# A change to a kernel

A Trainium2 kernel in raw Bass. Each change is traced through the code before it is run; then its result is given, and at the end why.

## The inputs

From the reference program:

~~~python
kernel_name = 'mk_dlrm_tower_d1_rec_r8_6dd591'
~~~

The reference program's inputs, by name, type and shape:

~~~text
dense_ctx: float32 [2048, 16]
ids: int32 [2048, 39]
tbl_0: float32 [1000, 16]
tbl_1: float32 [1000, 16]
tbl_2: float32 [1250, 16]
tbl_3: float32 [125000, 16]
tbl_4: float32 [1250, 16]
tbl_5: float32 [1000, 16]
tbl_6: float32 [1250, 16]
tbl_7: float32 [1000, 16]
tbl_8: float32 [12500, 16]
tbl_9: float32 [1000, 16]
tbl_10: float32 [1000, 16]
tbl_11: float32 [1250, 16]
tbl_12: float32 [12500, 16]
tbl_13: float32 [1250, 16]
tbl_14: float32 [1000, 16]
tbl_15: float32 [12500, 16]
tbl_16: float32 [125000, 16]
tbl_17: float32 [125000, 16]
tbl_18: float32 [12500, 16]
tbl_19: float32 [12500, 16]
tbl_20: float32 [125000, 16]
tbl_21: float32 [125000, 16]
tbl_22: float32 [1000, 16]
tbl_23: float32 [12500, 16]
tbl_24: float32 [12500, 16]
tbl_25: float32 [125000, 16]
tbl_26: float32 [125000, 16]
tbl_27: float32 [12500, 16]
tbl_28: float32 [125000, 16]
tbl_29: float32 [1250, 16]
tbl_30: float32 [12500, 16]
tbl_31: float32 [12500, 16]
tbl_32: float32 [1000, 16]
tbl_33: float32 [1000, 16]
tbl_34: float32 [125000, 16]
tbl_35: float32 [12500, 16]
tbl_36: float32 [125000, 16]
tbl_37: float32 [1250, 16]
tbl_38: float32 [125000, 16]
W_top1: float32 [208, 512]
b_top1: float32 [512]
W_top2: float32 [512, 256]
b_top2: float32 [256]
W_top3: float32 [256, 1]
L0_rec_W0: float32 [1521, 128]
L0_rec_W1: float32 [2496, 128]
~~~

## The kernel

This version passes the check below. Lines that stand in the diff are not repeated here, as marked.

~~~python
import concourse.bass as bass
from concourse import mybir
from contextlib import ExitStack
P = 128
B = 2048
F = 39
D = 16
L = 128
H = L // 2
TILES = B // P
HALVES = 2
UNITS = TILES * HALVES
DH = D // HALVES
C = DH * P
BANK = 512
SH = 3
ROWS0 = SH * F
PRODUCTS0 = ((0, 0), (1, 0), (0, 1), (1, 1), (0, 2), (1, 2), (0, 3))
STEPS0 = len(PRODUCTS0)
TURNED = 20
RING = SH * TURNED + ROWS0
# ... lines 22 to 35 stand in the diff
M1, M2 = 512, 256
K1, K2 = M1 // P, M2 // P
CH = B // BANK
DENSE = 16
FP = mybir.dt.float32
FR = mybir.dt.float32r
U32 = mybir.dt.uint32
# ... lines 43 to 55 stand in the diff
    ctx = ExitStack()
    with ctx:
        def sb(name, shape, dt=FP):
            return ctx.enter_context(nc.sbuf_tensor(name, shape, dt))
        def sem(name):
            return ctx.enter_context(nc.semaphore(name))
        x_rows = nc.dram_tensor("x_rows", [UNITS, RING, C], FP, kind="Internal").ap()
        h_rows = nc.dram_tensor("h_rows", [UNITS, H, C], FP, kind="Internal").ap()
        ident = sb("ident", [P, P])
# ... lines 65 to 103 stand in the diff
        b2 = small[:, K1:K1 + K2]
        wt3 = small[:, K1 + K2:K1 + 2 * K2]
        psA = ctx.enter_context(nc.psum_tensor("psA", [P, 2 * C], FP))
        psB = ctx.enter_context(nc.psum_tensor("psB", [P, 2 * C], FP))
        ids_loaded = sem("ids_loaded")
        ident_loaded = sem("ident_loaded")
        dense_loaded = sem("dense_loaded")
        w0_loaded = sem("w0_loaded")
        w0_made = sem("w0_made")
        w0_hi_made = sem("w0_hi_made")
        w0_lo_made = sem("w0_lo_made")
        w1_loaded = sem("w1_loaded")
        w1_raw_loaded = sem("w1_raw_loaded")
        w1_hi_made = sem("w1_hi_made")
        w1_lo_made = sem("w1_lo_made")
        small_loaded = sem("small_loaded")
        top_loaded = sem("top_loaded")
        gathered = [sem(f"gathered{n}") for n in range(2)]
        wrapped = sem("wrapped")
        spread = sem("spread")
        x_turned = sem("x_turned")
        x_kept = sem("x_kept")
        x_stored = [sem(f"x_stored{n}") for n in range(2)]
        base_a_loaded = [sem(f"base_a_loaded{n}") for n in range(2)]
        base_b_loaded = [sem(f"base_b_loaded{n}") for n in range(2)]
        more_loaded = [sem(f"more_loaded{n}") for n in range(NR)]
        lay_loaded = [sem(f"lay_loaded{n}") for n in range(NX)]
        hlay_loaded = [sem(f"hlay_loaded{n}") for n in range(NH)]
        z_made = sem("z_made")
        z_used = sem("z_used")
        z_hi_made = sem("z_hi_made")
        z_lo_made = sem("z_lo_made")
        relu0_done = sem("relu0_done")
        relu1_done = sem("relu1_done")
        h_stored = [sem(f"h_stored{n}") for n in range(2)]
        sum_step = sem("sum_step")
        sum0_done = sem("sum0_done")
        sum1_done = sem("sum1_done")
        top1_done = sem("top1_done")
        top1_kept = sem("top1_kept")
        top2_done = sem("top2_done")
        top2_kept = sem("top2_kept")
        top3_done = sem("top3_done")
        y_kept = sem("y_kept")
        y_stored = sem("y_stored")
        block = ctx.enter_context(nc.Block())
        @block.sync
        def _(sp):
# ... lines 152 to 184 stand in the diff
                if 0 < u < UNITS - 2:
                    load_bases(u + 2)
                    load_more(u + 2, 1)
                if u + 1 < UNITS:
                    load_lay(u + 1, 0)
                if 0 < u < UNITS - 2:
                    load_more(u + 2, 2)
                if u + 1 < UNITS:
                    load_lay(u + 1, 1)
                if 0 < u < UNITS - 2:
                    load_more(u + 2, 3)
                if u + 1 < UNITS:
                    for k in range(U):
                        load_hlay(u + 1, k)
                    load_lay(u + 1, 2)
                if u == 0:
                    load_bases(2)
                    for t in range(1, 4):
                        load_more(2, t)
            sp.dma_start(ids_all[:, :, :], ids.bitcast(U32)).then_inc(ids_loaded, 16)
            sp.dma_start(ident[:, :], ident_in).then_inc(ident_loaded, 16)
            sp.dma_start(w0_raw_a, w0_a).then_inc(w0_loaded, 16)
            sp.dma_start(w0_raw_b, w0_b).then_inc(w0_loaded, 16)
            sp.dma_start(w1_raw, w1_split).then_inc(w1_raw_loaded, 16)
            sp.dma_start(w1[:, :, :], w1_whole).then_inc(w1_loaded, 16)
            sp.dma_start(small[:, :], top_small).then_inc(small_loaded, 16)
            sp.dma_start(feat_d[0:H, :], dense_t).then_inc(dense_loaded, 16)
            load_bases(0)
            for t in range(1, 4):
                load_more(0, t)
            load_lay(0, 0)
            load_bases(1)
            for t in range(1, 4):
                load_more(1, t)
            for k in range(U):
                load_hlay(0, k)
            load_lay(0, 1)
            load_lay(0, 2)
# ... lines 223 to 230 stand in the diff
        @block.gpsimd
        def _(pool):
            pool.wait_ge(ids_loaded, 16)
            for t in range(TILES):
                if t >= 2:
                    pool.wait_ge(spread, 2 * t - 2)
                for f in range(F):
                    nc.gpsimd.indirect_dma_start(emb[t % 2][:, f * D:(f + 1) * D], None, tables[f],
                                                 bass.IndirectOffsetOnAxis(ids_all[:, t, f:f + 1], 0)).then_inc(gathered[t % 2], 16)
        @block.tensor
        def _(pe):
            def turn_x(u):
                pe.wait_ge(spread, u + 1)
                if u >= 2:
                    pe.wait_ge(relu0_done, u - 1)
# ... lines 246 to 303 stand in the diff
                    if c:
                        pe.wait_ge(top1_kept, (c - 1) * K1 + m + 1)
                    nc.tensor.matmul(psA[:, m * BANK:(m + 1) * BANK], wt1c[:, m * P:(m + 1) * P], feat_c[:, cs],
                                     start=True, stop=False)
                    nc.tensor.matmul(psA[:, m * BANK:(m + 1) * BANK], wt1d[:, m * P:(m + 1) * P], feat_d[:, cs],
                                     start=False, stop=True).then_inc(top1_done, 1)
            pe.wait_ge(top_loaded, 16)
            pe.wait_ge(small_loaded, 16)
            pe.wait_ge(dense_loaded, 16)
            pe.wait_ge(relu1_done, UNITS)
            pe.wait_ge(sum0_done, TILES)
            pe.wait_ge(sum1_done, TILES)
            top1(0)
            for c in range(CH):
                if c + 1 < CH:
                    top1(c + 1)
                for m in range(K2):
                    if c:
                        pe.wait_ge(top2_kept, (c - 1) * K2 + m + 1)
                    for k in range(K1):
                        pe.wait_ge(top1_kept, c * K1 + k + 1)
                        mm = nc.tensor.matmul(psB[:, m * BANK:(m + 1) * BANK], wt2[:, k, m * P:(m + 1) * P],
                                              hid1[c % 2][:, k, :], start=(k == 0), stop=(k == K1 - 1))
                    mm.then_inc(top2_done, 1)
                if c:
                    pe.wait_ge(y_kept, c)
                for k in range(K2):
                    pe.wait_ge(top2_kept, c * K2 + k + 1)
                    mm = nc.tensor.matmul(psB[0:1, K2 * BANK:(K2 + 1) * BANK], wt3[:, k:k + 1], hid2[c % 2][:, k, :],
                                          start=(k == 0), stop=(k == K2 - 1))
                mm.then_inc(top3_done, 1)
        @block.scalar
        def _(act):
            def wrap(t):
                act.wait_ge(gathered[t % 2], 16 * F * (t // 2) + 16 * F)
                nc.scalar.activation(emb[t % 2][:, F * D:], emb[t % 2][:, 0:(SH - 1) * D], ACT.Copy).then_inc(wrapped, 1)
            def spread_x(u):
                act.wait_ge(wrapped, u // 2 + 1)
                if u >= 2:
                    act.wait_ge(x_turned, u - 1)
                e = emb[u // 2 % 2][:, :]
                src = bass.AP(e.tensor, e.offset + DH * (u % 2), [list(e.ap[0]), [1, DH], [D, F], [D, SH]])
                dst = emb_spread[u % 2][:, :, :].rearrange("p d (f b) -> p d f b", f=F)
                nc.scalar.activation(dst, src, ACT.Copy).then_inc(spread, 1)
            def keep_x(u):
# ... lines 349 to 361 stand in the diff
                nc.scalar.activation(half(r0, u), half(psA, u), ACT.Relu).then_inc(relu0_done, 1)
# ... lines 363 to 396 stand in the diff
            spread_x(0)
# ... lines 398 to 405 stand in the diff
            act.wait_ge(w1_lo_made, 1)
            relu1(UNITS - 1)
            def top1_keep(c):
                for m in range(K1):
                    act.wait_ge(top1_done, c * K1 + m + 1)
                    if c >= 2:
                        act.wait_ge(top2_done, (c - 1) * K2)
                    nc.scalar.activation(hid1[c % 2][:, m, :], psA[:, m * BANK:(m + 1) * BANK], ACT.Relu,
                                         bias=b1[:, m:m + 1]).then_inc(top1_kept, 1)
            act.wait_ge(small_loaded, 16)
            top1_keep(0)
            for c in range(CH):
                if c + 1 < CH:
                    top1_keep(c + 1)
                for m in range(K2):
                    act.wait_ge(top2_done, c * K2 + m + 1)
                    if c >= 2:
                        act.wait_ge(top3_done, c - 1)
                    nc.scalar.activation(hid2[c % 2][:, m, :], psB[:, m * BANK:(m + 1) * BANK], ACT.Relu,
                                         bias=b2[:, m:m + 1]).then_inc(top2_kept, 1)
                act.wait_ge(top3_done, c + 1)
                nc.scalar.activation(y_row[:, c * BANK:(c + 1) * BANK], psB[0:1, K2 * BANK:(K2 + 1) * BANK],
# ... lines 428 to 477 stand in the diff
                    nc.vector.tensor_tensor(r[rows, 0:width], r[rows, 0:width], r[rows, width:2 * width],
                                            ALU.add).then_inc(sum_step, 1)
                    dve.wait_ge(sum_step, 3 * n + step + 1)
                    width //= 2
                nc.vector.tensor_tensor(out, r[rows, 0:width], r[rows, width:2 * width], ALU.add).then_inc(done, 1)
            def sum0(t):
                dve.wait_ge(relu0_done, 2 * t + 2)
                sum_over_d(r0, slice(H, P), 2 * t, feat_d[H:P, t * P:(t + 1) * P], sum0_done)
            def sum1(t):
# ... lines 487 to 514 stand in the diff
def kernel(**inputs):
    import numpy as np
    import concourse.bacc as bacc
    from concourse.bass_utils import run_bass_kernel_spmd
    nc = bacc.Bacc("TRN2", target_bir_lowering=False, num_devices=1)
    arrays = {}
    def given(name, value=None):
        a = np.ascontiguousarray(inputs[name] if value is None else value)
        arrays[f"in_{name}"] = a
        return nc.dram_tensor(f"in_{name}", a.shape, mybir.dt.from_np(a.dtype), kind="ExternalInput").ap()
    ids = np.asarray(inputs["ids"]).reshape(TILES, P, F).transpose(1, 0, 2)
    dense = np.zeros((H, B), np.float32)
    dense[0:DENSE] = np.asarray(inputs["dense_ctx"]).T
    W0 = np.asarray(inputs["L0_rec_W0"])
    w0_a = np.zeros((ROWS0, STEPS0, L), np.float32)
    w0_b = np.zeros((ROWS0, STEPS0, L), np.float32)
    for s, (c, t) in enumerate(PRODUCTS0):
        for p in range(ROWS0):
            i, b = divmod(p, SH)
            one, two = (i + TURNED * c) % F, (i + b + SH * t) % F
            if (c, t, b) != (1, 0, 0):
                w0_a[p, s] = W0[one * F + two]
                if one != two:
                    w0_b[p, s] = W0[two * F + one]
    W1 = np.asarray(inputs["L0_rec_W1"])
    w1 = np.zeros((P, STEPS1, L), np.float32)
    for s in range(STEPS1):
        v, k = divmod(s, U)
        for p in range(P):
            g, q = divmod(p, Q)
            if V * q + v < F:
                w1[p, s] = W1[(V * q + v) * H + U * g + k]
    W_top1 = np.asarray(inputs["W_top1"])
    top = np.zeros((P, 2 * C), np.float32)
    top[:, 0:M1] = W_top1[H:H + L]
    top[0:DENSE, M1:2 * M1] = W_top1[H + L:]
    top[H:P, M1:2 * M1] = W_top1[0:H]
    top[:, 2 * M1:] = np.asarray(inputs["W_top2"]).reshape(K1, P, M2).transpose(1, 0, 2).reshape(P, K1 * M2)
    small = np.concatenate([np.asarray(inputs["b_top1"]).reshape(K1, P).T, np.asarray(inputs["b_top2"]).reshape(K2, P).T,
# ... lines 554 to 560 stand in the diff
~~~

## The check

Each version is built for the chip and then run in the instruction-level simulator with its race detector on. The run must end, and the outputs must be finite and agree with the reference within bounds. A version can fail by a data race, a semaphore race, a deadlock, NaN or inf, wrong values, a read of memory that it has not written, or a refusal by the build. The simulator fills memory that was never written with NaN and refuses most reads of bytes that still belong to an earlier tile.

## Change 1, to the kernel above

~~~diff
--- before.py
+++ after.py
@@ -22,14 +22,15 @@
 Q, V = 8, 5
 G, U = 16, 4
 STEPS1 = U * V
-STEPS = STEPS0 + STEPS1
-SPLIT0 = (0, 3, 6)
-SPLIT1 = (1, 3, 6, 10, 11, 16, 17)
-WHOLE0 = tuple(s for s in range(STEPS0) if s not in SPLIT0)
-WHOLE1 = tuple(s for s in range(STEPS1) if s not in SPLIT1)
-AFTER = (0, 1, 2, 3, 4, 5, 6)
-NZ = 4
-NS = 2
+OPS0 = (STEPS0 + 1) // 2
+OPS1 = STEPS1 // 2
+OPS = OPS0 + OPS1
+SPLIT0 = (0,)
+SPLIT1 = (2, 3, 5, 8)
+SSTEP0 = (0, 1)
+SSTEP1 = tuple(2 * b + n for b in SPLIT1 for n in range(2))
+WSTEP1 = tuple(s for s in range(STEPS1) if s not in SSTEP1)
+NZ = 3
 NR = 4
 NX = 4
 NH = 8
@@ -43,13 +44,16 @@
 ALU = mybir.AluOpType
 ACT = mybir.ActivationFunctionType
 def turn_before(u):
-    return 14 if u == 0 else 2
-def at0(u, s):
-    return s if u == 0 else STEPS0 + STEPS * (u - 1) + AFTER[s] + 1 + s
-def at1(u, s):
-    return STEPS0 + STEPS * u + s + (sum(a < s for a in AFTER) if u < UNITS - 1 else 0)
-WHOLE_AT = sorted([at0(u, s) for u in range(UNITS) for s in WHOLE0] + [at1(u, s) for u in range(UNITS) for s in WHOLE1])
-SPLIT_AT = sorted([at0(u, s) for u in range(UNITS) for s in SPLIT0] + [at1(u, s) for u in range(UNITS) for s in SPLIT1])
+    return 7 if u == 0 else 1
+def at0(u, a):
+    return a if u == 0 else OPS0 + OPS * (u - 1) + 2 * a + 1
+def at1(u, b):
+    return OPS0 + OPS * u + b + (min(b, OPS0) if u < UNITS - 1 else 0)
+def steps0(a):
+    return range(2 * a, min(2 * a + 2, STEPS0))
+WHOLE_AT = sorted([at0(u, a) for u in range(UNITS) for a in range(OPS0) if a not in SPLIT0] +
+                  [at1(u, b) for u in range(UNITS) for b in range(OPS1) if b not in SPLIT1])
+SPLIT_AT = sorted([at0(u, a) for u in range(UNITS) for a in SPLIT0] + [at1(u, b) for u in range(UNITS) for b in SPLIT1])
 WHOLE_NO = {place: n for n, place in enumerate(WHOLE_AT)}
 SPLIT_NO = {place: n for n, place in enumerate(SPLIT_AT)}
 def tower(nc, ids, tables, ident_in, dense_t, w0_a, w0_b, w1_whole, w1_split, top, top_small, y):
@@ -65,39 +69,42 @@
         ids_all = sb("ids_all", [P, TILES, F], U32)
         emb = [sb(f"emb{n}", [P, (F + SH - 1) * D]) for n in range(2)]
         emb_spread = [sb(f"emb_spread{n}", [P, DH, ROWS0]) for n in range(2)]
-        base_a = sb("base_a", [P, 2 * C])
-        base_b = sb("base_b", [P, 2 * C])
+        bases = sb("bases", [P, 4 * C])
         x_ring = sb("x_ring", [P, 2 * C])
         x_more = sb("x_more", [P, NR * C])
         x_lay = [sb(f"x_lay{n}", [P, C]) for n in range(NX)]
-        h_lay = [sb(f"h_lay{n}", [P, C]) for n in range(NH)]
-        z = [sb(f"z{n}", [P, C]) for n in range(NZ)]
-        z_split = [sb(f"z_split{n}", [P, C]) for n in range(NS)]
-        z_hi = [sb(f"z_hi{n}", [P, C], FR) for n in range(NS)]
-        z_lo = [sb(f"z_lo{n}", [P, C], FR) for n in range(NS)]
+        h_lay = sb("h_lay", [P, NH * C])
+        z = [sb(f"z{n}", [P, 2 * C]) for n in range(NZ)]
+        z_split = sb("z_split", [P, 2 * C])
+        z_hi = sb("z_hi", [P, 2 * C], FR)
+        z_lo = sb("z_lo", [P, 2 * C], FR)
         r0 = sb("r0", [P, 2 * C])
         r1 = sb("r1", [P, 2 * C])
         w0 = sb("w0", [ROWS0, STEPS0, L])
-        w0_hi = sb("w0_hi", [ROWS0, len(SPLIT0), L], FR)
-        w0_lo = sb("w0_lo", [ROWS0, len(SPLIT0), L], FR)
-        w1 = sb("w1", [P, len(WHOLE1), L])
-        w1_hi = sb("w1_hi", [P, len(SPLIT1), L], FR)
-        w1_lo = sb("w1_lo", [P, len(SPLIT1), L], FR)
+        w0_hi = sb("w0_hi", [ROWS0, len(SSTEP0), L], FR)
+        w0_lo = sb("w0_lo", [ROWS0, len(SSTEP0), L], FR)
+        w1 = sb("w1", [P, len(WSTEP1), L])
+        w1_hi = sb("w1_hi", [P, len(SSTEP1), L], FR)
+        w1_lo = sb("w1_lo", [P, len(SSTEP1), L], FR)
         small = sb("small", [P, K1 + K2 + K2])
         feat_d = sb("feat_d", [P, B])
         feat_c = sb("feat_c", [P, B])
         def half(t, u):
             return t[:, (u % 2) * C:(u % 2 + 1) * C]
+        def base(u, c):
+            return bases[:, (u % 2 * 2 + c) * C:(u % 2 * 2 + c + 1) * C]
+        def hlay(u, k):
+            return h_lay[:, (u % 2 * U + k) * C:(u % 2 * U + k + 1) * C]
         def more(u, t):
             n = (3 * u + t - 1) % NR
             return x_more[:, n * C:(n + 1) * C]
         w0_raw_a = r0[0:ROWS0, 0:STEPS0 * L].rearrange("p (s l) -> p s l", s=STEPS0)
         w0_raw_b = r0[0:ROWS0, C:C + STEPS0 * L].rearrange("p (s l) -> p s l", s=STEPS0)
-        w1_raw = r1[:, 0:len(SPLIT1) * L].rearrange("p (s l) -> p s l", s=len(SPLIT1))
-        wt1c = base_a[:, 0:M1]
-        wt1d = base_a[:, M1:2 * M1]
-        wt2 = base_a[:, 2 * M1:2 * M1 + K1 * M2].rearrange("p (k n) -> p k n", k=K1)
-        hid1 = [base_b[:, :].rearrange("p (k c) -> p k c", k=K1), x_ring[:, :].rearrange("p (k c) -> p k c", k=K1)]
+        w1_raw = r1[:, 0:len(SSTEP1) * L].rearrange("p (s l) -> p s l", s=len(SSTEP1))
+        wt1c = bases[:, 0:M1]
+        wt1d = bases[:, M1:2 * M1]
+        wt2 = bases[:, 2 * M1:2 * M1 + K1 * M2].rearrange("p (k n) -> p k n", k=K1)
+        hid1 = [bases[:, 2 * C:4 * C].rearrange("p (k c) -> p k c", k=K1), x_ring[:, :].rearrange("p (k c) -> p k c", k=K1)]
         hid2 = [x_more[:, n * C:(n + 1) * C].rearrange("p (k c) -> p k c", k=K2) for n in range(2)]
         y_row = x_more[0:1, 2 * C:4 * C]
         b1 = small[:, 0:K1]
@@ -152,33 +159,30 @@
             def load_bases(u):
                 sp.wait_ge(x_stored[u % 2], 32 * (u // 2) + 32)
                 if u >= 2:
-                    sp.wait_ge(z_made, at0(u - 2, STEPS0 - 1) + 1)
+                    sp.wait_ge(z_made, at0(u - 2, OPS0 - 1) + 1)
                 a = x_rows[u, 0:ROWS0:SH, :].unsqueeze(1).to_broadcast([F, SH, C])
-                sp.dma_start(half(base_a, u)[0:ROWS0, :], a).then_inc(base_a_loaded[u % 2], 16)
+                sp.dma_start(base(u, 0)[0:ROWS0, :], a).then_inc(base_a_loaded[u % 2], 16)
                 b = x_rows[u, SH * TURNED:RING:SH, :].unsqueeze(1).to_broadcast([F, SH, C])
-                sp.dma_start(half(base_b, u)[0:ROWS0, :], b).then_inc(base_b_loaded[u % 2], 16)
+                sp.dma_start(base(u, 1)[0:ROWS0, :], b).then_inc(base_b_loaded[u % 2], 16)
             def load_more(u, t):
                 n = 3 * u + t - 1
                 if n >= NR:
                     pu, pt = divmod(n - NR, 3)
-                    last = max(s for s in range(STEPS0) if PRODUCTS0[s][1] == pt + 1)
-                    sp.wait_ge(z_made, at0(pu, last) + 1)
+                    sp.wait_ge(z_made, at0(pu, pt + 1) + 1)
                 sp.dma_start(more(u, t), x_rows[u, 3 * SH * t:3 * SH * t + P, :]).then_inc(more_loaded[n % NR], 16)
             def load_lay(u, v):
                 n = V * u + v
                 if n >= NX:
                     pu, pv = divmod(n - NX, V)
-                    sp.wait_ge(z_made, at1(pu, U * pv + U - 1) + 1)
+                    sp.wait_ge(z_made, at1(pu, 2 * pv + 1) + 1)
                 src = x_rows[u, SH * v:SH * (v + V * (Q - 1)) + 1:SH * V, :].unsqueeze(0).to_broadcast([G, Q, C])
                 sp.dma_start(x_lay[n % NX][:, :], src).then_inc(lay_loaded[n % NX], 16)
             def load_hlay(u, k):
-                n = U * u + k
                 sp.wait_ge(h_stored[u % 2], 16 * (u // 2) + 16)
-                if n >= NH:
-                    pu, pk = divmod(n - NH, U)
-                    sp.wait_ge(z_made, at1(pu, U * (V - 1) + pk) + 1)
+                if u >= 2:
+                    sp.wait_ge(z_made, at1(u - 2, 2 * (V - 1) + k // 2) + 1)
                 src = h_rows[u, k:k + U * (G - 1) + 1:U, :].unsqueeze(1).to_broadcast([G, Q, C])
-                sp.dma_start(h_lay[n % NH][:, :], src).then_inc(hlay_loaded[n % NH], 16)
+                sp.dma_start(hlay(u, k), src).then_inc(hlay_loaded[u % 2 * U + k], 16)
             def body(u):
                 load_lay(u, 3)
                 load_lay(u, 4)
@@ -223,8 +227,8 @@
             for u in range(UNITS):
                 body(u)
                 if u == UNITS - 2:
-                    sp.wait_ge(z_made, at0(UNITS - 1, STEPS0 - 1) + 1)
-                    sp.dma_start(base_a[:, :], top).then_inc(top_loaded, 16)
+                    sp.wait_ge(z_made, at0(UNITS - 1, OPS0 - 1) + 1)
+                    sp.dma_start(bases[:, 0:2 * C], top).then_inc(top_loaded, 16)
             sp.wait_ge(y_kept, CH)
             sp.dma_start(y.rearrange("b o -> o b"), y_row).then_inc(y_stored, 16)
             sp.wait_ge(y_stored, 16)
@@ -246,58 +250,66 @@
                 for d in range(DH):
                     last = nc.tensor.transpose(half(psA, u)[0:ROWS0, d * P:(d + 1) * P], emb_spread[u % 2][:, d, :], ident[:, :])
                 last.then_inc(x_turned, 1)
-            def product(ps, place, k, w, first, last):
+            def product(ps, place, k, weights, first, last):
                 pe.wait_ge(z_made, place + 1)
-                for c in range(C // BANK):
-                    cs = slice(c * BANK, (c + 1) * BANK)
-                    mm = nc.tensor.matmul(ps[:, cs], w, z[WHOLE_NO[place] % NZ][0:k, cs], start=first, stop=last)
+                zz = z[WHOLE_NO[place] % NZ]
+                for n, w in enumerate(weights):
+                    for c in range(C // BANK):
+                        cs = slice(c * BANK, (c + 1) * BANK)
+                        mm = nc.tensor.matmul(ps[:, cs], w, zz[0:k, n * C + c * BANK:n * C + (c + 1) * BANK],
+                                              start=first and n == 0, stop=last and n == len(weights) - 1)
                 mm.then_inc(z_used, 1)
             def split_product(ps, place, k, w_hi, w_lo, first, last):
-                n = SPLIT_NO[place]
-                pe.wait_ge(z_hi_made, n + 1)
-                for c in range(C // BANK):
-                    cs = slice(c * BANK, (c + 1) * BANK)
-                    nc.tensor.matmul(ps[:, cs], w_hi, z_hi[n % NS][0:k, cs], start=first, stop=False)
-                for c in range(C // BANK):
-                    cs = slice(c * BANK, (c + 1) * BANK)
-                    nc.tensor.matmul(ps[:, cs], w_lo, z_hi[n % NS][0:k, cs], start=False, stop=False)
-                pe.wait_ge(z_lo_made, n + 1)
-                for c in range(C // BANK):
-                    cs = slice(c * BANK, (c + 1) * BANK)
-                    mm = nc.tensor.matmul(ps[:, cs], w_hi, z_lo[n % NS][0:k, cs], start=False, stop=last)
+                m = SPLIT_NO[place]
+                for n in range(2):
+                    pe.wait_ge(z_hi_made, 2 * m + n + 1)
+                    for w in (w_hi[n], w_lo[n]):
+                        for c in range(C // BANK):
+                            cs = slice(c * BANK, (c + 1) * BANK)
+                            nc.tensor.matmul(ps[:, cs], w, z_hi[0:k, n * C + c * BANK:n * C + (c + 1) * BANK],
+                                             start=first and n == 0 and w is w_hi[0], stop=False)
+                pe.wait_ge(z_lo_made, m + 1)
+                for n in range(2):
+                    for c in range(C // BANK):
+                        cs = slice(c * BANK, (c + 1) * BANK)
+                        mm = nc.tensor.matmul(ps[:, cs], w_hi[n], z_lo[0:k, n * C + c * BANK:n * C + (c + 1) * BANK],
+                                              start=False, stop=last and n == 1)
                 mm.then_inc(z_used, 1)
-            def step0(u, s):
-                if s == 0:
+            def op0(u, a):
+                if a == 0:
                     pe.wait_ge(x_kept, u + 1)
-                if s in SPLIT0:
-                    n = SPLIT0.index(s)
-                    split_product(half(psA, u), at0(u, s), ROWS0, w0_hi[:, n, :], w0_lo[:, n, :], s == 0, s == STEPS0 - 1)
+                if a in SPLIT0:
+                    hi = [w0_hi[:, SSTEP0.index(s), :] for s in steps0(a)]
+                    lo = [w0_lo[:, SSTEP0.index(s), :] for s in steps0(a)]
+                    split_product(half(psA, u), at0(u, a), ROWS0, hi, lo, a == 0, a == OPS0 - 1)
                 else:
-                    product(half(psA, u), at0(u, s), ROWS0, w0[:, s, :], s == 0, s == STEPS0 - 1)
-            def step1(u, s):
-                if s == 0 and u >= 2:
+                    product(half(psA, u), at0(u, a), ROWS0, [w0[:, s, :] for s in steps0(a)], a == 0, a == OPS0 - 1)
+            def op1(u, b):
+                if b == 0 and u >= 2:
                     pe.wait_ge(relu1_done, u - 1)
-                if s in SPLIT1:
-                    n = SPLIT1.index(s)
-                    split_product(half(psB, u), at1(u, s), P, w1_hi[:, n, :], w1_lo[:, n, :], s == 0, s == STEPS1 - 1)
+                steps = (2 * b, 2 * b + 1)
+                if b in SPLIT1:
+                    hi = [w1_hi[:, SSTEP1.index(s), :] for s in steps]
+                    lo = [w1_lo[:, SSTEP1.index(s), :] for s in steps]
+                    split_product(half(psB, u), at1(u, b), P, hi, lo, b == 0, b == OPS1 - 1)
                 else:
-                    product(half(psB, u), at1(u, s), P, w1[:, WHOLE1.index(s), :], s == 0, s == STEPS1 - 1)
+                    product(half(psB, u), at1(u, b), P, [w1[:, WSTEP1.index(s), :] for s in steps], b == 0, b == OPS1 - 1)
             pe.wait_ge(ident_loaded, 16)
             turn_x(0)
             turn_x(1)
             pe.wait_ge(w0_made, 1)
             pe.wait_ge(w0_lo_made, 1)
-            for s in range(STEPS0):
-                step0(0, s)
+            for a in range(OPS0):
+                op0(0, a)
             pe.wait_ge(w1_loaded, 16)
             pe.wait_ge(w1_lo_made, 1)
             for u in range(UNITS):
-                for s in range(STEPS1):
-                    if s == turn_before(u) and u + 2 < UNITS:
+                for b in range(OPS1):
+                    if b == turn_before(u) and u + 2 < UNITS:
                         turn_x(u + 2)
-                    step1(u, s)
-                    if s in AFTER and u + 1 < UNITS:
-                        step0(u + 1, AFTER.index(s))
+                    op1(u, b)
+                    if b < OPS0 and u + 1 < UNITS:
+                        op0(u + 1, b)
             def top1(c):
                 cs = slice(c * BANK, (c + 1) * BANK)
                 for m in range(K1):
@@ -349,13 +361,13 @@
                 act.wait_ge(x_turned, u + 1)
                 if u >= 2:
                     act.wait_ge(x_stored[u % 2], 32 * (u // 2))
-                    act.wait_ge(z_made, at0(u - 2, 1) + 1)
+                    act.wait_ge(z_made, at0(u - 2, 0) + 1)
                 nc.scalar.activation(half(x_ring, u)[0:ROWS0, :], half(psA, u)[0:ROWS0, :], ACT.Copy).then_inc(x_kept, 1)
                 act.wait_ge(x_kept, u + 1)
                 act.dma_start(x_rows[u, 0:ROWS0, :], half(x_ring, u)[0:ROWS0, :]).then_inc(x_stored[u % 2], 16)
                 act.dma_start(x_rows[u, ROWS0:RING, :], half(x_ring, u)[0:RING - ROWS0, :]).then_inc(x_stored[u % 2], 16)
             def relu0(u):
-                act.wait_ge(z_used, at0(u, STEPS0 - 1) + 1)
+                act.wait_ge(z_used, at0(u, OPS0 - 1) + 1)
                 if u >= 2:
                     act.wait_ge(h_stored[u % 2], 16 * (u // 2))
                     act.wait_ge(sum0_done, u // 2)
@@ -363,34 +375,41 @@
                 act.wait_ge(relu0_done, u + 1)
                 act.dma_start(h_rows[u, :, :], half(r0, u)[0:H, :]).then_inc(h_stored[u % 2], 16)
             def relu1(u):
-                act.wait_ge(z_used, at1(u, STEPS1 - 1) + 1)
+                act.wait_ge(z_used, at1(u, OPS1 - 1) + 1)
                 if u >= 2:
                     act.wait_ge(sum1_done, u // 2)
                 nc.scalar.activation(half(r1, u), half(psB, u), ACT.Relu).then_inc(relu1_done, 1)
             def high(place, k):
-                n = SPLIT_NO[place]
+                m = SPLIT_NO[place]
                 act.wait_ge(z_made, place + 1)
-                if n >= NS:
-                    act.wait_ge(z_used, SPLIT_AT[n - NS] + 1)
-                nc.scalar.activation(z_hi[n % NS][0:k, :], z_split[n % NS][0:k, :], ACT.Copy).then_inc(z_hi_made, 1)
+                if m >= 1:
+                    act.wait_ge(z_used, SPLIT_AT[m - 1] + 1)
+                for n in range(2):
+                    nc.scalar.activation(z_hi[0:k, n * C:(n + 1) * C], z_split[0:k, n * C:(n + 1) * C],
+                                         ACT.Copy).then_inc(z_hi_made, 1)
             def body(u):
-                for s in range(STEPS1):
-                    if s == turn_before(u) - 2 and u + 2 < UNITS:
+                for b in range(OPS1):
+                    if b == 0 and 0 < u < UNITS - 2:
                         if u % 2 == 0:
                             wrap(u // 2 + 1)
                         spread_x(u + 2)
-                    if s == turn_before(u) + 4 and u + 2 < UNITS:
+                    if b in SPLIT1:
+                        high(at1(u, b), P)
+                    if b in SPLIT0 and u + 1 < UNITS:
+                        high(at0(u + 1, b), ROWS0)
+                    if b == 0 and u >= 1:
+                        relu1(u - 1)
+                    if b == 3 and 0 < u < UNITS - 2:
                         keep_x(u + 2)
-                    if s in SPLIT1:
-                        high(at1(u, s), P)
-                    if s in AFTER and AFTER.index(s) in SPLIT0 and u + 1 < UNITS:
-                        high(at0(u + 1, AFTER.index(s)), ROWS0)
-                    if s == 1 and u >= 1:
-                        relu1(u - 1)
-                    if s == 11 and u + 1 < UNITS:
+                    if b == 5 and u + 1 < UNITS:
                         relu0(u + 1)
+                    if b == 5 and u == 0:
+                        wrap(1)
+                        spread_x(2)
+                    if b == 8 and u == 0:
+                        keep_x(2)
             act.wait_ge(w0_made, 1)
-            nc.scalar.activation(w0_hi[:, :, :], w0[:, 0:STEPS0:3, :], ACT.Copy).then_inc(w0_hi_made, 1)
+            nc.scalar.activation(w0_hi[:, :, :], w0[:, 0:len(SSTEP0), :], ACT.Copy).then_inc(w0_hi_made, 1)
             act.wait_ge(w1_raw_loaded, 16)
             nc.scalar.activation(w1_hi[:, :, :], w1_raw, ACT.Copy).then_inc(w1_hi_made, 1)
             wrap(0)
@@ -398,8 +417,8 @@
             spread_x(1)
             keep_x(0)
             keep_x(1)
-            for s in SPLIT0:
-                high(at0(0, s), ROWS0)
+            for a in SPLIT0:
+                high(at0(0, a), ROWS0)
             relu0(0)
             for u in range(UNITS):
                 body(u)
@@ -428,50 +447,49 @@
                                      ACT.Copy).then_inc(y_kept, 1)
         @block.vector
         def _(dve):
-            def make(place, k, a, b):
+            def make(place, k, a, b, n):
                 if place in SPLIT_NO:
-                    n = SPLIT_NO[place]
-                    if n >= NS:
-                        dve.wait_ge(z_lo_made, n - NS + 1)
-                    out = z_split[n % NS]
+                    if SPLIT_NO[place] >= 1:
+                        dve.wait_ge(z_lo_made, SPLIT_NO[place])
+                    out = z_split
                 else:
-                    n = WHOLE_NO[place]
-                    if n >= NZ:
-                        dve.wait_ge(z_used, WHOLE_AT[n - NZ] + 1)
-                    out = z[n % NZ]
-                nc.vector.tensor_tensor(out[0:k, :], a[0:k, :], b[0:k, :], ALU.mult).then_inc(z_made, 1)
+                    if WHOLE_NO[place] >= NZ:
+                        dve.wait_ge(z_used, WHOLE_AT[WHOLE_NO[place] - NZ] + 1)
+                    out = z[WHOLE_NO[place] % NZ]
+                nc.vector.tensor_tensor(out[0:k, 0:n * C].rearrange("p (n c) -> p n c", n=n),
+                                        a[0:k, :].rearrange("p (n c) -> p n c", n=n),
+                                        b[0:k, :].unsqueeze(1).to_broadcast([k, n, C]), ALU.mult).then_inc(z_made, 1)
             def low(place, k):
-                n = SPLIT_NO[place]
-                dve.wait_ge(z_hi_made, n + 1)
-                if n >= NS:
-                    dve.wait_ge(z_used, SPLIT_AT[n - NS] + 1)
-                nc.vector.tensor_tensor(z_lo[n % NS][0:k, :], z_split[n % NS][0:k, :], z_hi[n % NS][0:k, :].bitcast(FP),
+                m = SPLIT_NO[place]
+                dve.wait_ge(z_hi_made, 2 * m + 2)
+                if m >= 1:
+                    dve.wait_ge(z_used, SPLIT_AT[m - 1] + 1)
+                nc.vector.tensor_tensor(z_lo[0:k, :], z_split[0:k, :], z_hi[0:k, :].bitcast(FP),
                                         ALU.subtract).then_inc(z_lo_made, 1)
-            def step0(u, s):
-                c, t = PRODUCTS0[s]
-                if s == 0:
+            def op0(u, a):
+                if a == 0:
                     dve.wait_ge(x_kept, u + 1)
                     dve.wait_ge(base_a_loaded[u % 2], 16 * (u // 2) + 16)
-                if s == 1:
                     dve.wait_ge(base_b_loaded[u % 2], 16 * (u // 2) + 16)
-                if t:
-                    n = 3 * u + t - 1
-                    dve.wait_ge(more_loaded[n % NR], 16 * (n // NR) + 16)
-                make(at0(u, s), ROWS0, half((base_a, base_b)[c], u), more(u, t) if t else half(x_ring, u))
-            def step1(u, s):
-                v, k = divmod(s, U)
-                nx = V * u + v
-                nh = U * u + k
-                if k == 0:
-                    dve.wait_ge(lay_loaded[nx % NX], 16 * (nx // NX) + 16)
+                else:
+                    m = 3 * u + a - 1
+                    dve.wait_ge(more_loaded[m % NR], 16 * (m // NR) + 16)
+                n = len(steps0(a))
+                make(at0(u, a), ROWS0, bases[:, u % 2 * 2 * C:(u % 2 * 2 + n) * C], more(u, a) if a else half(x_ring, u), n)
+            def op1(u, b):
+                v, j = divmod(b, 2)
+                m = V * u + v
+                if j == 0:
+                    dve.wait_ge(lay_loaded[m % NX], 16 * (m // NX) + 16)
                 if v == 0:
-                    dve.wait_ge(hlay_loaded[nh % NH], 16 * (nh // NH) + 16)
-                make(at1(u, s), P, h_lay[nh % NH], x_lay[nx % NX])
+                    for k in (2 * j, 2 * j + 1):
+                        dve.wait_ge(hlay_loaded[u % 2 * U + k], 16 * (u // 2) + 16)
+                first = (u % 2 * U + 2 * j) * C
+                make(at1(u, b), P, h_lay[:, first:first + 2 * C], x_lay[m % NX], 2)
             def low_before(place):
-                if place - 1 in SPLIT_NO and place != STEPS0:
-                    k = ROWS0 if place - 1 in ROWS0_AT else P
-                    low(place - 1, k)
-            ROWS0_AT = {at0(u, s) for u in range(UNITS) for s in SPLIT0}
+                if place - 1 in SPLIT_NO:
+                    low(place - 1, ROWS0 if place - 1 in AT0 else P)
+            AT0 = {at0(u, a) for u in range(UNITS) for a in SPLIT0}
             def sum_over_d(r, rows, n, out, done):
                 width = C
                 for step in range(3):
@@ -487,28 +505,27 @@
                 dve.wait_ge(relu1_done, 2 * t + 2)
                 sum_over_d(r1, slice(0, P), 2 * t + 1, feat_c[:, t * P:(t + 1) * P], sum1_done)
             def body(u):
-                for s in range(STEPS1):
-                    step1(u, s)
-                    low_before(at1(u, s))
-                    if s in AFTER and u + 1 < UNITS:
-                        step0(u + 1, AFTER.index(s))
-                        low_before(at0(u + 1, AFTER.index(s)))
-                    if s == 8 and u % 2 == 0 and u >= 2:
+                for b in range(OPS1):
+                    op1(u, b)
+                    low_before(at1(u, b))
+                    if b < OPS0 and u + 1 < UNITS:
+                        op0(u + 1, b)
+                        low_before(at0(u + 1, b))
+                    if b == 4 and u % 2 == 0 and u >= 2:
                         sum1(u // 2 - 1)
-                    if s == 8 and u % 2 == 1:
+                    if b == 4 and u % 2 == 1:
                         sum0(u // 2)
             dve.wait_ge(w0_loaded, 32)
             nc.vector.tensor_tensor(w0[:, :, :], w0_raw_a, w0_raw_b, ALU.add).then_inc(w0_made, 1)
             dve.wait_ge(w0_hi_made, 1)
-            nc.vector.tensor_tensor(w0_lo[:, :, :], w0[:, 0:STEPS0:3, :], w0_hi[:, :, :].bitcast(FP),
+            nc.vector.tensor_tensor(w0_lo[:, :, :], w0[:, 0:len(SSTEP0), :], w0_hi[:, :, :].bitcast(FP),
                                     ALU.subtract).then_inc(w0_lo_made, 1)
             dve.wait_ge(w1_hi_made, 1)
             nc.vector.tensor_tensor(w1_lo[:, :, :], w1_raw, w1_hi[:, :, :].bitcast(FP),
                                     ALU.subtract).then_inc(w1_lo_made, 1)
-            for s in range(STEPS0):
-                step0(0, s)
-                low_before(at0(0, s))
-            low(at0(0, STEPS0 - 1), ROWS0)
+            for a in range(OPS0):
+                op0(0, a)
+                low_before(at0(0, a))
             for u in range(UNITS):
                 body(u)
             sum1(TILES - 1)
@@ -554,7 +571,7 @@
                             np.asarray(inputs["W_top3"]).reshape(K2, P).T], axis=1)
     y = nc.dram_tensor("out_y", (B, 1), FP, kind="ExternalOutput").ap()
     tower(nc, given("ids", ids), [given(f"tbl_{f}") for f in range(F)], given("ident", np.eye(P, dtype=np.float32)),
-          given("dense", dense), given("w0_a", w0_a), given("w0_b", w0_b), given("w1_whole", w1[:, WHOLE1, :]),
-          given("w1_split", w1[:, SPLIT1, :]), given("top", top), given("top_small", small), y)
+          given("dense", dense), given("w0_a", w0_a), given("w0_b", w0_b), given("w1_whole", w1[:, WSTEP1, :]),
+          given("w1_split", w1[:, SSTEP1, :]), given("top", top), given("top_small", small), y)
     r = run_bass_kernel_spmd(nc, [arrays], core_ids=[0])
     return r.results[0]["out_y"]
~~~

### Trace

1. The diff, hunk by hunk.
 - Constants: products pair up into ops (OPS0 = 4, OPS1 = 10, OPS = 14). SPLIT0 and SPLIT1 now name ops, NZ is 3 and NS is gone.
 - Places: `turn_before`, `at0`, `at1`, WHOLE_AT and SPLIT_AT.
 - SBUF: `bases` and `h_lay` merge. `z` is three double-width slots. `z_split`, `z_hi` and `z_lo` become one double-width buffer each. Weight counts change.
 - Sync: load waits use op places, and `top` goes to `bases[:, 0:2C]`.
 - Tensor: `product`, `split_product`, `op0`, `op1` and their loop.
 - Scalar: `keep_x`, `relu0`, `relu1`, `high` and the order in `body`.
 - Vector: `make`, `low`, `op0`, `op1`, `low_before`, the order in `body`, and the removed trailing `low`.
 - Host: `w1` is indexed by WSTEP1 and SSTEP1.

2. Is there space? Bytes per partition, in declaration order: 512 + 2496 + 5248 + 7488 + 16384 (bases) + 8192 + 16384 + 16384 + 32768 (h_lay) + 24576 (z) + 24576 (split, hi, lo) + 16384 (r0, r1) + 3584 + 2048 + 6144 + 8192 + 32 + 16384 = 207776. The Trainium skill's SBUF page gives about 208 KiB usable. That leaves about 5,000 bytes, so it fits.

3. Do the places form a bijection? For u < 31, `at1` gives offsets 0, 2, 4, 6, 8, 9, 10, 11, 12, 13 from 4 + 14u, and `at0(u+1, a)` gives 1, 3, 5, 7. Together they cover 0..13. For u = 31 the term `(min(b, OPS0) if u < UNITS - 1 else 0)` is 0, so the places are 438..447, with no layer-0 op between them. The issue order in the tensor and vector loops matches in both cases.

4. Are the operands sound? `make` reads `a` as `[k, n, C]` and broadcasts `b` over n, with an output of the same shape. Op a = 0 takes bases c = 0 and c = 1 with `x_ring`, which matches PRODUCTS0 steps 0 and 1. Op a = 3 has n = 1 and takes base 0 with t = 3, which matches step 6. For layer 1, b = 2v + j reads hlay 2j and 2j+1 with x_lay v, steps 4v+2j and 4v+2j+1. The pairing is right.

5. Are the accumulation flags right? In `split_product`, `start=first and n == 0 and w is w_hi[0]` is true once for each of the two banks. The later `w_lo`, n = 1 and `z_lo` products pass start False. Only the last `z_lo` product of n = 1 can stop the group. Each bank is started once.

6. Weights: SSTEP0 = (0, 1), and `w0[:, 0:2, :]` feeds `w0_hi` and `w0_lo`. SSTEP1 = (4, 5, 6, 7, 10, 11, 16, 17) has 8 entries, so `w1_raw` uses 1024 of the 2048 columns of `r1`. WSTEP1 has 12. The shapes agree on both sides.

7. Does the scalar order hold a cycle early? At u = 0, `spread_x(2)` is issued at b = 5, ahead of `turn_x(2)` at PE b = 7, and `keep_x(2)` at b = 8 follows. For u > 0, `spread_x(u+2)` at b = 0 waits for `x_turned` u + 1, which `turn_x(u)` supplied earlier. `relu0(u+1)` at b = 5 follows op0(u+1, 3), issued at b = 3. No cycle shows here.

8. Is the single `z_split` safe and live in a middle unit? The split offsets are 1 (`at0(u+1, 0)`), 4, 6, 9 and 12, and the next is 15. `make` of a split place waits `z_lo_made >= SPLIT_NO[place]`, so every earlier split must have had its `low`. `low(p)` is issued by `low_before(p + 1)`, after the make of p + 1. For 4 and 6 the queue reads make 4, make 5, low 4, make 6, and the wait at 6 is met. All gaps are at least 2, so units 0..30 run.

9. The prologue: place 0 is split, and `low(0)` follows the make of place 1. Place 3 is whole, so the removed `low(at0(0, STEPS0 - 1), ROWS0)` is not needed. Place 4 is whole and `low_before(4)` finds 3 absent. Place 5 is split and waits for 1, which is met.

10. The last unit: does a gap of 2 survive with no layer-0 ops? The splits b = 2, 3, 5, 8 stand at 440, 441, 443 and 446. Numbers 440 and 441 are adjacent. There is 1 split in the prologue and 5 in each of units 0..30, which makes 156, so SPLIT_NO[440] = 156 and SPLIT_NO[441] = 157.

11. Vector trips of `body(31)`. At b = 2, `make(440)` waits for `z_lo_made` 156, which is met once the unit-30 splits have had their lows: its last, at 436, is served by `low_before(437)`. It writes `z_split`, then `low_before(440)` looks at 439, which is whole, and issues nothing. `if b < OPS0 and u + 1 < UNITS` is false. At b = 3, `op1(31, 3)` calls `make(441)`, which executes `dve.wait_ge(z_lo_made, 157)`. The count stands at 156.

12. Can anything else raise `z_lo_made`? Its only increment is in `low`, on the vector engine, and `low(440)` comes from `low_before(441)`, the line after `op1(31, 3)`. The wait stands ahead of its own producer in the same in-order stream. The old form used `dve.wait_ge(z_lo_made, n - NS + 1)` with NS = 2, asking one fewer, which let adjacent splits through.

13. The other engines follow. PE waits in op 440 for `z_lo_made` 157, scalar waits in `high` for the make of 441, and the final tower never starts. No timing releases it.

14. Forecast: the operands and the space hold, and no earlier unordered access was found in the traced places. The stall at place 441 of unit 31 is certain on every schedule, so a deadlock is expected.

Verdict before the run: it deadlocks (chance of passing: 3 in 100).

### Result

The version deadlocked.

~~~text
DeadlockException: Deadlock detected!
simulate(): machine quiescent with 41 timeline(s) still parked — deadlock:
  core 0 I-10676: parked on SemWait { wait: SyncWait { sync_type: semaphore, id: 144, ant_name: Some("z_lo_made"), wait_mode: sem_ge_imm, wait_value: Some(157), wait_reg: None }, receive_overhead_ns: 7 }
  core 0 I-1069: parked on SemWait { wait: SyncWait { sync_type: semaphore, id: 157, ant_name: Some("y_kept"), wait_mode: sem_ge_imm, wait_value: Some(4), wait_reg: None }, receive_overhead_ns: 0 }
  core 0 I-10734: parked on SemWait { wait: SyncWait { sync_type: semaphore, id: 96, ant_name: Some("barrier_Pool_Activation_PE_DVE_SP_gather"), wait_mode: sem_ge_imm, wait_value: Some(4), wait_reg: None }, receive_overhead_ns: 8 }
  core 0 I-7054: parked on SemWait { wait: SyncWait { sync_type: semaphore, id: 144, ant_name: Some("z_lo_made"), wait_mode: sem_ge_imm, wait_value: Some(157), wait_reg: None }, receive_overhead_ns: 29 }
[cut]
~~~

## Trying a fix

Steps 11 and 12 found it: I-10676 parked on z_lo_made at 157 is the wait of make(441), placed ahead of low(440), its producer. The repair must issue that low before a split make whose predecessor is split; whole places keep the later order.

~~~diff
--- before.py
+++ after.py
@@ -507,6 +507,10 @@
             def body(u):
                 for b in range(OPS1):
+                    place = at1(u, b)
+                    if place in SPLIT_NO:
+                        low_before(place)
                     op1(u, b)
-                    low_before(at1(u, b))
+                    if place not in SPLIT_NO:
+                        low_before(place)
                     if b < OPS0 and u + 1 < UNITS:
                         op0(u + 1, b)
~~~

At 441 the vector queue now reads make 440, low 440, make 441, make 442, low 441. Scalar's high(440) needs only make 440 and earlier PE work, so z_lo_made reaches 157. Elsewhere a split follows a whole place, so the order is unchanged and each low is still issued once. Space does not change. The risk left is the final tower on the merged `bases`, which never ran; its reuse appears ordered by z_made and top1_done. Chance of passing: 88 in 100.

The patched version passed the check.

The run confirms that the reordered vector stream completes and that the final tower on the merged `bases` agrees with the reference; the patched version was not run on a chip. The patch cures the fault. It adds no order that one `z_split` does not already demand and keeps the whole change, but leaves no other vector op between make 440 and low 440. With the present `SPLIT0` and `SPLIT1`, no other printed place needs mending.

## Why change 1 failed

The code supplies the deciding rule: with one `z_split`, a split make may start only after the previous split's low, so that low must stand earlier on the vector stream. Before the change, `NS = 2` gave adjacent splits separate buffers and asked for one low fewer. A chip would hang too, since the Trainium skill's page on debugging hangs names unsatisfiable semaphore waits as a cause. No chip was run.

The trace in hindsight. The forecast of a deadlock was right, and steps 10 to 12 decided it. Step 8 had shown why units 0 to 30 escape: their splits stand at least 2 places apart. Recounting the 207776 bytes, the place numbers and the split numbers changes nothing. The failing run already bore out the space fit of step 2, since the build produced a program that ran. The patched version reordered one low in the last unit and passed, so no second fault was hidden behind the stall from this check.

To carry over. When a change shortens a ring of buffers, list the successive users of each slot in every unit, above all the last, where interleaved work drops out. Where a release and the next user's wait stand on one in-order stream, check that the release is issued first.
